# A change to a kernel

A Trainium2 kernel in raw Bass for eight cores. Each change is traced through the code before it is run; then its result is given, and at the end why.

## The inputs

From the reference program:

~~~python
kernel_name = 'mk_seq_preln_d1_jaxref_1024_10f608'
def setup_inputs(seed: int = 0):
    np.random.seed(seed)
    _w = jnp.asarray
    def _L0_attn_setup():
        import jax, jax.numpy as jnp
        import numpy as np
        DIM = 1024
        HEADS = 16
        DHEAD = 64
        INNER = HEADS * DHEAD
        B, N = (1, 2048)
        ROPE_BASE = 10000.0
        LN_EPS = 1e-05
        def rope_tables(seq_len, d, dtype):
            theta = 1.0 / ROPE_BASE ** (jnp.arange(0, d, 2, dtype=dtype) / d)
            pos = jnp.arange(seq_len, dtype=dtype)
            freqs = pos[:, None] * theta[None, :]
            emb = jnp.concatenate([freqs, freqs], axis=-1)
            return (jnp.cos(emb), jnp.sin(emb))
        def apply_rotary(x, cos, sin):
            x1, x2 = (x[..., ::2], x[..., 1::2])
            x_rot = jnp.stack([-x2, x1], axis=-1).reshape(x.shape)
            return x * cos + x_rot * sin
        key = jax.random.key(seed)
        ks = jax.random.split(key, 6)
        x = jax.random.normal(ks[0], (B, N, DIM), dtype=jnp.float32)
        gamma = jnp.ones((DIM,), dtype=jnp.float32)
        Wq = jax.random.normal(ks[1], (DIM, INNER), dtype=jnp.float32) * 0.02
        Wkv = jax.random.normal(ks[2], (DIM, 2 * INNER), dtype=jnp.float32) * 0.02
        W_bilinear = jnp.eye(DHEAD, dtype=jnp.float32)[None] + jax.random.normal(ks[3], (HEADS, DHEAD, DHEAD), dtype=jnp.float32) * 0.02
        Wo = jax.random.normal(ks[4], (INNER, DIM), dtype=jnp.float32) * 0.02
        return {'x': x, 'gamma': gamma, 'Wq': Wq, 'Wkv': Wkv, 'W_bilinear': W_bilinear, 'Wo': Wo}
    _L0_attn_in = _L0_attn_setup()
    def _L0_ffn_setup():
        import jax, jax.numpy as jnp
        import numpy as np
        B, S, D, H, E, K = (4, 1024, 1024, 2048, 8, 2)
        key = jax.random.key(seed)
        ks = jax.random.split(key, 5)
        s = 0.02
        return {'x': jax.random.normal(ks[0], (B, S, D), jnp.float32), 'W1': jax.random.normal(ks[1], (E, H, D), jnp.float32) * s, 'b1': jnp.zeros((E, H), jnp.float32), 'W2': jax.random.normal(ks[2], (E, D, H), jnp.float32) * s, 'b2': jnp.zeros((E, D), jnp.float32), 'Wg': jax.random.normal(ks[3], (E, D), jnp.float32) * s, 'bg': jnp.zeros((E,), jnp.float32)}
    _L0_ffn_in = _L0_ffn_setup()
    _d = {
        "L0_attn_x": _L0_attn_in["x"],
        "L0_attn_gamma": _L0_attn_in["gamma"],
        "L0_attn_Wq": _L0_attn_in["Wq"],
        "L0_attn_Wkv": _L0_attn_in["Wkv"],
        "L0_attn_W_bilinear": _L0_attn_in["W_bilinear"],
        "L0_attn_Wo": _L0_attn_in["Wo"],
        "L0_ffn_W1": _L0_ffn_in["W1"],
        "L0_ffn_b1": _L0_ffn_in["b1"],
        "L0_ffn_W2": _L0_ffn_in["W2"],
        "L0_ffn_b2": _L0_ffn_in["b2"],
        "L0_ffn_Wg": _L0_ffn_in["Wg"],
        "L0_ffn_bg": _L0_ffn_in["bg"],
    }
    _x0 = _d["L0_attn_x"]
    _d["L0_attn_x"] = jax.random.normal(jax.random.fold_in(jax.random.key(seed), 1), (4, 4096, 1024), dtype=_x0.dtype)
    del _x0
    return _d
~~~

## The kernel

This version passes the check below. Parts that the changes do not touch are left out, as marked.

~~~python
import itertools
import numpy as np
import ml_dtypes
from contextlib import ExitStack
import concourse.bass as bass
import concourse.mybir as mybir
from concourse.bass_utils import run_bass_kernel_spmd
F32 = mybir.dt.float32
BF16 = mybir.dt.bfloat16
U32 = mybir.dt.uint32
AF = mybir.ActivationFunctionType
ALU = mybir.AluOpType
AX = mybir.AxisListType
SEQ = 4096
OWN = 2048
D = 1024
# ... lines 17 to 19 left out
HID = 2048
NEXP = 8
EPS = 1e-5
SHIFT = 40.0
CAP = 640
NJ = CAP // 128
NY = 4
# ... lines 27 to 32 stand in the diff
SBUF_BYTES = 207 * 1024
class Arena:
    def __init__(self, nc, st):
        self.words = SBUF_BYTES // 4
        self.t = st.enter_context(nc.sbuf_tensor("arena", [128, self.words], F32))
        self.off = 0
        self.marks = []
    def _alloc(self, bytes_pp):
        off = (self.off + 63) // 64 * 64
        assert off + bytes_pp <= SBUF_BYTES, f"arena overflow: {off}+{bytes_pp}"
        self.off = off + bytes_pp
        return off
    def f32(self, cols, rows=128):
        off = self._alloc(cols * 4)
        return self.t[0:rows, off // 4: off // 4 + cols]
    def bf16(self, cols, rows=128):
        off = self._alloc(cols * 2 + (cols * 2) % 4)
        nw = (cols * 2 + 3) // 4
        return self.t[0:rows, off // 4: off // 4 + nw].bitcast(BF16)[:, 0:cols]
    def u32(self, cols):
        return self.f32(cols).bitcast(U32)
# ... lines 54 to 56 left out
        self.off = self.marks.pop()
# ... lines 58 to 64 left out
def build_nc():
# ... lines 66 to 76 left out
    b2 = dt("b2", [NEXP, D], F32, kind="ExternalInput").ap()
# ... lines 78 to 89 left out
    xbuf = dt("xbuf", [NEXP * OWN, XW // 2], F32).ap()
    aod = dt("aod", [7, 128, OWN], BF16).ap()
    w1h = dt("w1h", [NEXP, 128, 8 * HID], BF16).ap()
    w2h = dt("w2h", [NEXP, 128, 16 * D], BF16).ap()
    out = dt("out", [OWN + CAP, D], F32, kind="ExternalOutput").ap()
    with ExitStack() as st:
        S = Sems(nc, st)
        A = Arena(nc, st)
        PB = st.enter_context(nc.psum_tensor("PB", [128, 4096], F32))
        pb = [PB[:, i * 512:(i + 1) * 512] for i in range(8)]
# ... lines 100 to 102 left out
        c_ones128b = A.bf16(128)
# ... lines 104 to 109 left out
        c_iota = A.f32(40)
        c_tok = A.u32(16)
# ... lines 112 to 115 left out
        s_bias = A.f32(NPAIR)
        s_nm = A.f32(4)
        s_bv = A.f32(16, rows=1)
# ... lines 119 to 124 stand in the diff
        a_wk = A.bf16(D)
        a_wq = A.bf16(D)
        a_wv = A.bf16(2 * D)
        a_raw = [A.bf16(512) for _ in range(3)]
        a_t1 = [A.bf16(512) for _ in range(3)]
        a_sw = [A.bf16(512) for _ in range(3)]
        a_qr = [A.bf16(512) for _ in range(2)]
        a_sqk = [A.bf16(512) for _ in range(4)]
        a_sqq = [A.bf16(512) for _ in range(4)]
# ... lines 134 to 148 left out
        A.off = base + 135 * KB
        a_xnT = A.bf16(8 * SEQ).rearrange("p (d t) -> p d t", t=SEQ)
        A.off = base
# ... lines 152 to 155 left out
        A.off = base + 131 * KB
# ... lines 157 to 161 left out
        f_ms = A.bf16(128)
# ... lines 163 to 170 left out
        f_cnt = A.f32(2)
# ... lines 172 to 176 left out
        A.off = base + 135 * KB
        a_aoT = A.bf16(8 * OWN)
        xr_w = A.f32(16 * XW // 2)
        f_xr = xr_w.bitcast(BF16).rearrange("p (m f) -> p m f", f=XW)
        f_tail = xr_w.rearrange("p (m f) -> p m f", f=XW // 2)[:, :, D // 2:D // 2 + 4]
        assert A.off <= SBUF_BYTES, A.off
        A.off = base + 99 * KB
        f_w1 = [A.bf16(8 * HID), None]
        A.off = base + 49 * KB
        f_w2 = [A.bf16(16 * D), None]
# ... lines 187 to 192 stand in the diff
        assert A.off <= p_off + NP * 2048
        A.off = k1_off
        n_x += [A.f32(D) for _ in range(2)]
        A.off = v1_off
        n_x += [A.f32(D) for _ in range(4)]
        assert A.off <= v1_end
# ... lines 199 to 281 left out
        UNITS = len(unit_no)
# ... lines 283 to 289 left out
                evac[u] = "fe", n_fe
        def emptied(e, q, kind, i):
            sem, count = evac[unit_no[q, kind, i]]
# ... lines 293 to 299 stand in the diff
        def pieces_of(q):
            for kind, i in units_of(q) if q < 8 else units_of_end():
                for piece in range(pieces_in(kind, i)):
                    yield kind, i, piece, piece == pieces_in(kind, i) - 1
        def piece_count(q):
            return sum(1 for _ in pieces_of(q))
# ... lines 306 to 312 left out
        def piece_pe(e, q, kind, i, piece, last):
# ... lines 314 to 316 left out
            bank = pb[6 + u % 2]
# ... lines 318 to 333 left out
            elif kind == "v":
# ... lines 335 to 338 left out
                for d in (piece % 4 * 2, piece % 4 * 2 + 1):
                    for h in range(2):
                        tok = tile * 128 + h * 64
# ... lines 342 to 369 left out
            if last:
                r.then_inc(S["fu"], 1)
        def weights_dve(e, q):
            gam = c_gamma.unsqueeze(2).broadcast_to((128, 8, 128))
            for k, (w, name) in enumerate(((a_wq, "wq"), (a_wk, "wk"))):
                e.wait_ge(S[name], 16 * (q + 1))
                w3 = w.rearrange("p (d f) -> p d f", d=8)
                e.tensor_tensor(out=w3, in0=w3, in1=gam, op=ALU.mult).then_inc(S["wsc"], 1)
# ... lines 378 to 385 left out
        def unit_dve(e, q, kind, i):
# ... lines 387 to 393 left out
            bank = pb[6 + u % 2]
# ... lines 395 to 433 left out
        def turn_dve(e, q, kind, i, toks):
# ... lines 435 to 441 left out
            if kind == "r":
# ... lines 443 to 449 left out
                elif q:
                    e.wait_ge(S["fu"], unit_no[q - 1, "n", 1] + 1)
                e.tensor_tensor(out=a_sqk[i % 4], in0=a_kT[q % 2][:, toks],
                                in1=a_kT[q % 2][:, toks], op=ALU.mult).then_inc(S["sqk"], 1)
            else:
                if 4 * q + i >= 2:
                    pq, pi = (4 * q + i - 2) // 4, (4 * q + i - 2) % 4
                    e.wait_ge(S["fu"], unit_no[pq, "b", pi] + 1)
                e.tensor_tensor(out=a_qr[i % 2], in0=a_t1[n % 3], in1=a_sw[n % 3],
                                op=ALU.add).then_inc(S["qr"], 1)
        def swap_dma(e, q, kind, i):
# ... lines 461 to 468 left out
            even, odd, _ = swap_sems(n)
# ... lines 470 to 487 left out
        def end_piece_pe(e, kind, i, piece, bank):
            m, oh = i // 2, i % 2
            if kind == "o":
# ... lines 491 to 495 left out
                for h in range(2):
                    tok = piece * OWN + m * 128 + h * 64
# ... lines 498 to 501 left out
            if kind == "l":
                e.wait_ge(S["quo"], 29 + m // 4)
                for h in range(2):
                    tok = 7 * OWN + m * 128 + h * 64
# ... lines 506 to 526 left out
            po = bank[:, 0:32]
            e.matmul(po, c_tri, f_ms[:, g * 32:(g + 1) * 32], start=True, stop=False)
            for m in range(4 * g):
                e.matmul(by_tile(po), c_ones128b,
                         f_ms[:, m * 8:(m + 1) * 8].unsqueeze(1).broadcast_to((128, 4, 8)),
                         start=False, stop=False)
            for t in range(3):
                m = 4 * g + t
# ... lines 535 to 540 stand in the diff
                                 start=(m == 0), stop=(m == 15))
            return r
        def end_unit_dve(e, kind, i):
# ... lines 544 to 554 left out
            bank = pb[6 + u % 2]
            if kind == "o":
                m, oh = i // 2, i % 2
                half = r_x[m % NR][:, oh * 512:(oh + 1) * 512]
                if oh == 0:
                    e.wait_ge(S[f"rx{m % NR}"], 16 * (m // NR + 1))
                e.wait_ge(S["fu"], u + 1)
                e.tensor_tensor(out=half, in0=half, in1=bank, op=ALU.add).then_inc(S["fe"], 1)
            elif kind == "l":
                m, oh = i // 2, i % 2
                half = r_x[m % NR][:, oh * 512:(oh + 1) * 512]
                emptied(e, 8, "o", i)
                e.wait_ge(S["fu"], u + 1)
                e.tensor_tensor(out=half, in0=half, in1=bank, op=ALU.add).then_inc(S["fe"], 1)
# ... lines 569 to 571 left out
                e.bn_stats(f_st[m % 2][:, oh * 6:oh * 6 + 6], half).then_inc(S["lst"], 1)
# ... lines 573 to 578 left out
            elif kind == "g":
                sl = slice(i * 8, (i + 1) * 8)
                e.wait_ge(S["fu"], u + 1)
                e.tensor_tensor(out=f_lg[:, sl], in0=bank[:, 0:8], in1=c_bg,
                                op=ALU.add).then_inc(S["fe"], 1)
                emptied(e, 8, "g", i)
# ... lines 585 to 587 left out
                if i % 4 == 3:
                    choose_dve(e, i // 4)
            else:
# ... lines 591 to 599 stand in the diff
                                op=ALU.add).then_inc(S["fe"], 1)
# ... lines 601 to 607 stand in the diff
            v, half, z, s1, s2 = f_rt[0], f_rt[1], f_rt[2:6], f_rt[6], f_rt[7]
            done = 12 * c
            if k == 0:
# ... lines 611 to 613 left out
                e.tensor_scalar(out=v, in0=f_mv[c % 2][:, 1:8:2], scalar1=EPS, scalar2=None,
                                op0=ALU.add).then_inc(S["lrt"], 1)
                e.wait_ge(S["lrt"], done + 1)
                e.tensor_scalar(out=half.bitcast(U32), in0=v.bitcast(U32), scalar1=1,
                                scalar2=None, op0=ALU.logical_shift_right).then_inc(S["lrt"], 1)
                e.wait_ge(S["lrt"], done + 2)
                e.tensor_scalar(out=z[0].bitcast(U32), in0=half.bitcast(U32), scalar1=-1.0,
                                scalar2=GUESS, op0=ALU.mult, op1=ALU.add).then_inc(S["lrt"], 1)
# ... lines 622 to 624 left out
            e.wait_ge(S["lrt"], done)
            e.tensor_tensor(out=s1, in0=v, in1=z[k - 1], op=ALU.mult).then_inc(S["lrt"], 1)
            e.wait_ge(S["lrt"], done + 1)
            e.scalar_tensor_tensor(out=s2, in0=s1, scalar=-1.0, in1=z[k - 1], op0=ALU.mult,
                                   op1=ALU.mult).then_inc(S["lrt"], 1)
            e.wait_ge(S["lrt"], done + 2)
            e.scalar_tensor_tensor(out=z[k], in0=s2, scalar=3.0 * factor * factor, in1=z[k - 1],
                                   op0=ALU.add, op1=ALU.mult).then_inc(S["lrt"], 1)
        def apply_end_dve(e, m):
            e.wait_ge(S["lrt"], 12 * (m // 4) + 12)
            k = m % 4
            e.tensor_scalar(out=f_xr[:, m, 0:D], in0=r_x[m % NR],
                            scalar1=f_mv[m // 4 % 2][:, 2 * k:2 * k + 1],
                            scalar2=f_rt[5][:, k:k + 1], op0=ALU.subtract,
                            op1=ALU.mult).then_inc(S["lap"], 1)
        def choose_dve(e, g):
            m0, c0 = 4 * g, 32 * g
# ... lines 642 to 651 left out
            e.tensor_tensor(out=by_tile(f_m2[:, csl]), in0=it, in1=over8(f_e[:, 16 + m0:20 + m0]),
                            op=ALU.is_equal).then_inc(S["gm"], 1)
            e.wait_ge(S["gm"], g + 1)
            e.tensor_tensor(out=f_ms[:, csl], in0=f_m1[:, csl], in1=f_m2[:, csl],
                            op=ALU.add).then_inc(S["gms"], 1)
        def weigh_dve(e, g):
# ... lines 658 to 660 left out
            e.tensor_scalar(out=f_ex[:, m0:m0 + 4], in0=f_dl[:, m0:m0 + 4], scalar1=1.0,
                            scalar2=None, op0=ALU.add).then_inc(S["gw"], 1)
# ... lines 663 to 665 left out
            e.tensor_tensor(out=f_w[:, w2c], in0=f_w[:, w1c], in1=f_dl[:, m0:m0 + 4],
                            op=ALU.mult).then_inc(S["gw"], 1)
# ... lines 668 to 672 left out
        def place_dve(e, g):
            m0, csl = 4 * g, slice(32 * g, 32 * g + 32)
            emptied(e, 8, "p", g)
            for k, mk in enumerate((f_m1, f_m2)):
                n = g * 2 + k
                e.tensor_tensor(out=f_pr, in0=f_p2, in1=mk[:, csl], op=ALU.mult).then_inc(
                    S["gpr"], 1)
                e.wait_ge(S["gpr"], n + 1)
                e.tensor_reduce(f_df[:, 4 * k:4 * k + 4], by_tile(f_pr), axis=AX.X,
                                op=ALU.add).then_inc(S["gdf"], 1)
# ... lines 683 to 685 left out
        def turned_act(e, m):
            u = unit_no[8, "x", m]
            e.wait_ge(S["fu"], u + 1)
            if m >= 2:
                e.wait_ge(S["fu"], unit_no[8, "g", m - 2] + 1)
# ... lines 691 to 696 left out
        def shift_dve(e, q, u, bank):
            def v(k):
                return s_bv[0:1, k:k + 1]
            e.tensor_reduce(s_bv[0:1, 0:2], bank[0:1, 0:256].rearrange("p (k t) -> p k t", k=2),
                            axis=AX.X, op=ALU.max).then_inc(S["fe"], 1)
# ... lines 702 to 709 left out
            for k in range(2):
                y, done = v(4 + 3 * k), 10 * q + 3 + 3 * k
# ... lines 712 to 770 left out
        def first_values_pe(e, tile):
            j, half = tile // 2, tile % 2
# ... lines 773 to 1003 left out
        def attn_act(e):
# ... lines 1005 to 1007 left out
            for n in range(1024):
# ... lines 1009 to 1012 left out
                if n >= NP:
                    e.wait_ge(S["av"], n - NP + 1)
# ... lines 1015 to 1022 left out
            e.wait_ge(S["av"], 1024)
            e.wait_ge(S["ss"], 256)
            e.wait_ge(S["quo"], 31)
            e.activation(out=a_av, in_=pb[4], func=AF.Copy).then_inc(S["aex"], 1)
            e.wait_ge(S["cast"], 16 * 16 * NEXP)
            e.dma_start(out=f_w2[0], in_=w2h[0]).then_inc(S["wa2"], 16)
# ... lines 1029 to 1035 left out
        def divide_dve(e, c, k):
            p, qc = c // 4, c % 4
            if k == 0:
                e.wait_ge(S["av"], 32 * (c + 1))
                if c:
                    e.wait_ge(S["quo"], c)
                if c < 31:
                    e.tensor_copy(a_av, pb[4]).then_inc(S["aev"], 1)
                e.wait_ge(S["ss"], 8 * (c + 1))
                e.tensor_copy(a_rec[64:128, :], pb[5][0:64, :]).then_inc(S["sx"], 1)
                e.wait_ge(S["sx"], c + 1)
                e.tensor_tensor(out=a_rec[64:128, :], in0=a_rec[64:128, :], in1=pb[5][64:128, :],
                                op=ALU.add).then_inc(S["sev"], 1)
# ... lines 1049 to 1065 left out
            if c >= 27:
                dst = a_aoT[:, p * OWN + qc * 512:p * OWN + (qc + 1) * 512]
                if c == 27:
                    e.wait_ge(S["fu"], unit_no[7, "z", 0] + 1)
# ... lines 1070 to 1074 left out
            e.tensor_tensor(out=dst, in0=a_av, in1=a_rec, op=ALU.mult).then_inc(S["quo"], 1)
        def attn_dve(e):
            for p in range(NPAIR):
                if p < 7:
                    weights_dve(e, p + 1)
# ... lines 1080 to 1085 stand in the diff
                    c = n // 32 - 1
                    if off == 20:
                        values_weights_dve(e, p + 1)
                    if c >= 0 and n % 32 in divide_at(c):
                        divide_dve(e, c, divide_at(c).index(n % 32))
                    for kind, i, piece, last in steps[off]:
                        if last and p < 7:
                            unit_dve(e, p + 1, kind, i)
                        elif last:
                            end_unit_dve(e, kind, i)
            rest = [(kind, i) for kind, i, piece, last in left if last]
            early = [k for k, (kind, i) in enumerate(rest) if kind == "l" and i >= 24][0]
# ... lines 1098 to 1103 left out
        def attn_sp(e):
# ... lines 1105 to 1126 left out
            e.wait_ge(S["fu"], unit_no[7, "z", 0] + 1)
# ... lines 1128 to 1130 left out
            for m in range(16):
                if m == 4:
                    e.wait_ge(S["av"], 7 * 128)
                    e.wait_ge(S["cast"], 16 * 16 * NEXP)
                    e.dma_start(out=f_w1[0], in_=w1h[0]).then_inc(S["wa1"], 16)
                emptied(e, 8, "l", 2 * m + 1)
                e.dma_start(out=out[m * 128:(m + 1) * 128, :], in_=r_x[m % NR]).then_inc(
                    S[f"ow{m % NR}"], 16)
                if m + NR < 16:
                    e.wait_ge(S["lap"], m + 1)
# ... lines 1141 to 1146 stand in the diff
        def end_pool(e):
            e.wait_ge(S["fu"], unit_no[7, "n", 1] + 1)
            e.dma_start(out=r_wo, in_=wo[:]).then_inc(S["wo"], 16)
            e.wait_ge(S["fill"], 16 * NEXP)
            e.wait_ge(S["gtok"], 1)
            for g in range(4):
                e.wait_ge(S["lap"], 4 * (g + 1))
                e.wait_ge(S["gw"], 4 * (g + 1))
# ... lines 1155 to 1167 stand in the diff
                attn_sp(e)
            def pool(e):
                e.dma_start(out=c_wbt, in_=wbt2[:]).then_inc(S["wbt"], 16)
# ... lines 1171 to 1174 left out
                for q in range(1, NPAIR):
                    weights_pool(e, q)
                    e.wait_ge(S["fu"], unit_no[q - 1, "n", 1] + 1)
# ... lines 1178 to 1194 left out
            blk.sync(sp)
            blk.gpsimd(pool)
            blk.scalar(act)
# ... lines 1198 to 1219 stand in the diff
        g_comb = A.f32(128)
        g_comb2 = A.f32(128)
        A.off = base + 135 * KB
        g_lnT = A.bf16(8 * OWN)
        g_hT = A.bf16(16 * 512)
        g_b2 = [A.f32(D) for _ in range(2)]
        g_t = A.f32(D)
# ... lines 1227 to 1245 stand in the diff
        def uses(b, n):
            return (n + NY - 1 - b) // NY
        def slots_pool(e, cap):
            for ex in range(NEXP):
                for j in range(NJ):
                    k = ex * NJ + j
                    e.wait_ge(S["yb"], k + 1)
                    if j == 0:
                        for b in range(NY):
                            e.wait_ge(S[f"ysc{b}"], 16 * uses(b, k))
                        if ex == 0:
                            stored(e)
                    rows = 128 if j < 4 else cap - 512
                    e.indirect_dma_start(
                        out=out[:], out_offset=bass.IndirectOffsetOnAxis(
                            ap=f_tok[ex % 2][0:rows, j:j + 1], axis=0),
                        in_=f_y[k % NY][0:rows, :], in_offset=None,
# ... lines 1263 to 1272 stand in the diff
            for d in range(8):
                r = e.transpose(pbV[k % 2][:, d * rows:(d + 1) * rows],
                                f_rowb[0:rows, j, d * 128:(d + 1) * 128],
                                c_ident[0:rows, 0:rows])
            r.then_inc(S["xtr"], 1)
        def turn_slots_act(e, ex, j, cap):
            k = ex * NJ + j
            rows = 128 if j < 4 else cap - 512
            e.wait_ge(S["xtr"], k + 1)
            if j == 0 and ex:
                e.wait_ge(S["hmm"], 32 * ex)
            e.activation(out=f_xT[:, 0:8 * cap].rearrange("p (d c) -> p d c", d=8)[
                :, :, j * 128:j * 128 + rows],
# ... lines 1286 to 1301 stand in the diff
                        if g == 0 and hf == 0 and ex:
                            e.wait_ge(S["ymm"], 2 * NJ * ex)
# ... lines 1304 to 1312 stand in the diff
                    e.dma_start(out=f_w1[ex % 2], in_=w1h[ex + 2]).then_inc(
# ... lines 1314 to 1390 stand in the diff
                    for oh in range(2):
                        k = t * 2 + oh
                        e.wait_ge(S["ymm"], k + 1)
                        src, at = pb[4 + k % 4][0:rows, :], slice(0, rows)
                        if rows == 64:
                            at = slice(oh * 64, (oh + 1) * 64)
                            src = pb[4 + k % 4][at, :]
# ... lines 1398 to 1410 stand in the diff
                    S["drs"], 16)
            e.wait_ge(S["gtr"], 16)
            for ex in range(NEXP):
                if ex >= 2:
                    e.wait_ge(S["dyev"], 32 * (ex - 1))
                e.dma_start(out=g_b2[ex % 2],
                            in_=b2[ex:ex + 1, :].broadcast_to((128, D))).then_inc(
                                S[f"db2{ex % 2}"], 16)
            for m in range(16):
                e.wait_ge(S["dyev"], 7 * 32 + 2 * (m + 1))
                e.dma_start(out=out[m * 128:(m + 1) * 128, :], in_=g_res[m]).then_inc(
# ... lines 1422 to 1428 stand in the diff
                e.wait_ge(S["dyev"], ex * 32)
                e.dma_start(out=f_w2[0], in_=w2t[ex]).then_inc(S["dw2"], 16)
        def dense_act(e):
            for ex in range(NEXP):
                for tc in range(4):
                    for hf in range(16):
                        n = (ex * 4 + tc) * 16 + hf
                        e.wait_ge(S["dhmm"], n + 1)
                        if hf == 0 and n:
                            e.wait_ge(S["dymm"], (ex * 4 + tc) * 8)
                        e.activation(out=g_hT[:, hf * 512:(hf + 1) * 512], in_=pb[hf % 4],
                                     func=AF.Relu,
                                     bias=c_b1[:, ex * 16 + hf:ex * 16 + hf + 1]).then_inc(
# ... lines 1442 to 1448 stand in the diff
                for d in range(8):
                    r = e.transpose(pbT[:, d * 128:(d + 1) * 128],
                                    f_xr[:, m, d * 128:(d + 1) * 128], c_ident)
                r.then_inc(S["gtr"], 1)
            for ex in range(NEXP):
                if ex:
                    e.wait_ge(S["dw1"], 16 * ex)
                else:
                    e.wait_ge(S["wa1"], 16)
                for tc in range(4):
# ... lines 1459 to 1474 left out
                    elif tc == 0:
                        e.wait_ge(S["wa2"], 16)
# ... lines 1477 to 1490 left out
        def dense_dve(e):
# ... lines 1492 to 1495 left out
            e.tensor_tensor(out=by_tile(g_comb2), in0=by_tile(f_m2), in1=w2b,
                            op=ALU.mult).then_inc(S["dc"], 1)
            e.wait_ge(S["dc"], 1)
            e.tensor_tensor(out=g_comb, in0=g_comb, in1=g_comb2, op=ALU.add).then_inc(S["dc"], 1)
# ... lines 1500 to 1505 left out
            for ex in range(NEXP):
                for m in range(16):
                    for oh in range(2):
# ... lines 1509 to 1516 left out
                        e.tensor_tensor(out=g_t[:, oh * 512:(oh + 1) * 512],
                                        in0=g_b2[ex % 2][:, oh * 512:(oh + 1) * 512],
                                        in1=pb[4 + (m * 2 + oh) % 4],
                                        op=ALU.add).then_inc(S["dyb"], 1)
                        e.wait_ge(S["dyb"], k + 1)
                        e.scalar_tensor_tensor(
# ... lines 1523 to 1526 left out
                            op0=ALU.mult, op1=ALU.add).then_inc(S["dyev"], 1)
# ... lines 1528 to 1607 left out
def make_in_maps(L0_attn_x, L0_attn_gamma, L0_attn_Wq, L0_attn_Wkv, L0_attn_W_bilinear,
                 L0_attn_Wo, L0_ffn_W1, L0_ffn_b1, L0_ffn_W2, L0_ffn_b2, L0_ffn_Wg,
                 L0_ffn_bg):
    C = np.ascontiguousarray
    x = np.asarray(L0_attn_x, dtype=np.float32)
    consts = _host_constants()
    A = np.asarray(L0_attn_W_bilinear, np.float32).transpose(0, 2, 1)
    wb_half = C(A.transpose(1, 0, 2).reshape(64, H * DH))
    wbt2 = np.concatenate([wb_half, wb_half], axis=0)
    shared = dict(
# ... lines 1618 to 1631 left out
        b2=C(np.asarray(L0_ffn_b2, np.float32)),
# ... lines 1633 to 1664 left out
~~~

## The check

Each version is built for the chip and then run in the instruction-level simulator with its race detector on. The run must end, and the outputs must be finite and agree with the reference within bounds. A version can fail by a data race, a semaphore race, a deadlock, NaN or inf, wrong values, a read of memory that it has not written, or a refusal by the build. The simulator fills memory that was never written with NaN and refuses most reads of bytes that still belong to an earlier tile.

## Change 1, to the kernel above

~~~diff
--- before.py
+++ after.py
@@ -27,6 +27,7 @@
 XW = D + 8
 NP = 11
 VT = 256
+EARLY = 256
 NR = 6
 KB = 1024
 GUESS = 1593424000.0
@@ -119,6 +120,8 @@
         n_st = [A.f32(12) for _ in range(4)]
         n_mv = [A.f32(4) for _ in range(4)]
         n_rs = [A.f32(6) for _ in range(4)]
+        f_pad = A.f32(8)
+        f_tot = A.f32(8)
         base = A.off = (A.off + 63) // 64 * 64
         a_cos = A.bf16(SEQ)
         a_sin = A.bf16(SEQ)
@@ -187,6 +190,22 @@
         A.off = base + 135 * KB
         f_w1[1] = A.bf16(8 * HID)
         f_w2[1] = A.bf16(16 * D)
+        A.off = base
+        f_xT = A.bf16(8 * CAP)
+        f_hT = A.bf16(16 * CAP)
+        f_y = [A.f32(D) for _ in range(NY)]
+        f_b2 = [[None, None], [None, A.f32(512)]]
+        assert A.off <= base + 49 * KB
+        A.off = base + 81 * KB
+        f_rows = A.f32(NJ * XW // 2)
+        f_rowb = f_rows.bitcast(BF16).rearrange("p (j f) -> p j f", f=XW)
+        f_rowt = f_rows.rearrange("p (j f) -> p j f", f=XW // 2)[:, :, D // 2:D // 2 + 4]
+        f_b2[0] = [A.f32(512) for _ in range(2)]
+        f_b2[1][0] = A.f32(512)
+        f_tok = [A.u32(NJ) for _ in range(2)]
+        f_wsel = [A.f32(NJ) for _ in range(2)]
+        f_wtmp = A.f32(NJ)
+        assert A.off <= base + 99 * KB
         A.off = p_off
         n_xn = [A.bf16(D) for _ in range(4)]
         n_x = [A.f32(D) for _ in range(3)]
@@ -293,7 +312,7 @@
             e.wait_ge(S[sem], count)
         FILLED = [off for off in range(6, 126) if off % 32 not in (1, 2)]
         WORK = {"b": 2.0, "n": 2.0, "t": 2.5, "z": 1.5, "w": 1.0, "r": 0.5, "s": 0.5}
-        FILLED_END = [off for off in range(21, 128) if off % 32 not in (1, 2, 3)]
+        FILLED_END = [off for off in range(20, 128) if off % 32 not in (1, 2, 3)]
         COST = {"o": 1.0, "l": 1.0, "x": 0.7, "g": 0.4, "w": 1.0, "p": 2.0, "e": 0.2, "a": 0.2}
         def pieces_in(kind, i):
             return {"k": 8, "q": 8, "v": 8, "o": 7, "x": 4, "g": 4, "w": i}.get(kind, 1)
@@ -535,6 +554,10 @@
                 r = e.matmul(by_tile(bank[:, (t + 1) * 8:32]), c_ones128b,
                              f_ms[:, m * 8:(m + 1) * 8].unsqueeze(1).broadcast_to(
                                  (128, 3 - t, 8)), start=False, stop=(t == 2))
+            if g == 2:
+                for m in range(12):
+                    r = e.matmul(bank[:, 32:40], c_ones128b, f_ms[:, m * 8:(m + 1) * 8],
+                                 start=(m == 0), stop=(m == 11))
             if g == 3:
                 for m in range(16):
                     r = e.matmul(bank[:, 32:40], c_ones128b, f_ms[:, m * 8:(m + 1) * 8],
@@ -591,9 +614,18 @@
                 if i == 3:
                     weigh_dve(e, i)
                 e.wait_ge(S["fu"], u + 1)
+                if i == 2:
+                    e.wait_ge(S["gz"], 1)
+                    e.tensor_scalar(out=f_tot[:, 0:1], in0=bank[:, 32:33], scalar1=-1.0,
+                                    scalar2=float(EARLY), op0=ALU.mult,
+                                    op1=ALU.add).then_inc(S["gpx"], 1)
+                    e.wait_ge(S["gpx"], 1)
+                    e.tensor_scalar(out=f_pad[:, 0:1], in0=f_tot[:, 0:1], scalar1=0.0,
+                                    scalar2=None, op0=ALU.max).then_inc(S["gpad"], 1)
                 if i == 3:
-                    e.tensor_reduce(f_cnt[:, 0:1], bank[:, 32:40], axis=AX.X,
-                                    op=ALU.max).then_inc(S["gcn"], 1)
+                    e.wait_ge(S["gio"], 1)
+                    e.tensor_tensor(out=f_tot, in0=bank[:, 32:40], in1=f_pad,
+                                    op=ALU.add).then_inc(S["gtt"], 1)
                 if i:
                     e.wait_ge(S["gpr"], 2 * i)
                 e.tensor_tensor(out=f_p2, in0=bank[:, 0:32], in1=c_iota[:, 8:40],
@@ -601,7 +633,16 @@
                 place_dve(e, i)
                 if i < 3:
                     weigh_dve(e, i)
-                else:
+                if i == 2:
+                    e.wait_ge(S["gpad"], 1)
+                    emptied(e, 8, "p", 2)
+                    e.tensor_scalar(out=c_iota[:, 8:40:8], in0=c_iota[:, 8:40:8],
+                                    scalar1=f_pad[:, 0:1], scalar2=None,
+                                    op0=ALU.add).then_inc(S["gio"], 1)
+                if i == 3:
+                    e.wait_ge(S["gtt"], 1)
+                    e.tensor_reduce(f_cnt[:, 0:1], f_tot, axis=AX.X,
+                                    op=ALU.max).then_inc(S["gcn"], 1)
                     e.wait_ge(S["gcn"], 1)
                     e.tensor_copy(f_flag, f_cnt[:, 0:1]).then_inc(S["flag"], 1)
         def root_end_dve(e, c, k):
@@ -1080,6 +1121,7 @@
                 else:
                     e.wait_ge(S["fu"], unit_no[7, "z", 0] + 1)
                     e.tensor_copy(f_tail[:, :, 0].bitcast(U32), c_tok).then_inc(S["gtok"], 1)
+                    e.memset(f_pad, 0.0).then_inc(S["gz"], 1)
                 steps, left = filling(p)
                 for off in range(128):
                     n = p * 128 + off
@@ -1141,6 +1183,18 @@
                     e.wait_ge(S[f"ow{m % NR}"], 16 * (m // NR + 1))
                     e.dma_start(out=r_x[m % NR], in_=x_roll[(m + NR) * 128:(m + NR + 1) * 128, :]
                                 ).then_inc(S[f"rx{m % NR}"], 16)
+            e.wait_ge(S["sc"], 16 * 24)
+            e.wait_ge(S["av"], 1024)
+            e.dma_start(out=f_rows.rearrange("p (j f) -> p j f", f=XW // 2)[:, 0:EARLY // 128, :],
+                        in_=xbuf[0:EARLY, :].rearrange("(j p) f -> p j f", p=128)).then_inc(
+                            S["rowa"], 16)
+            for oh in range(2):
+                e.dma_start(out=f_b2[0][oh],
+                            in_=b2[0:1, oh * 512:(oh + 1) * 512].broadcast_to((128, 512))
+                            ).then_inc(S["b20"], 16)
+        def scattered(e):
+            e.wait_ge(S["sc"], 16 * 24)
+            e.wait_ge(S["sc3"], 16 * 8)
         def stored(e):
             for b in range(NR):
                 e.wait_ge(S[f"ow{b}"], 16 * ((16 + NR - 1 - b) // NR))
@@ -1155,13 +1209,13 @@
                 e.wait_ge(S["gdu"], 2 * (g + 1))
                 for m in range(4 * g, 4 * g + 4):
                     for k in range(2):
-                        if g < 3 and m:
-                            e.wait_ge(S["sc"], 16 * (2 * m + k))
+                        if g < 3 and 2 * m + k >= 2:
+                            e.wait_ge(S["sc"], 16 * (2 * m + k - 1))
                         e.indirect_dma_start(
                             out=xbuf[:], out_offset=bass.IndirectOffsetOnAxis(
                                 ap=f_du[k][:, m:m + 1], axis=0),
                             in_=xr_w[:, m * XW // 2:(m + 1) * XW // 2],
-                            in_offset=None).then_inc(S["sc"], 16)
+                            in_offset=None).then_inc(S["sc" if g < 3 else "sc3"], 16)
         with nc.Block("attn") as blk:
             def sp(e):
                 begin_sp(e)
@@ -1198,22 +1252,6 @@
             blk.tensor(pe)
             blk.vector(dve)
         A.off = base
-        f_xT = A.bf16(8 * CAP)
-        f_hT = A.bf16(16 * CAP)
-        f_y = [A.f32(D) for _ in range(NY)]
-        f_b2 = [[None, None], [None, A.f32(512)]]
-        assert A.off <= base + 49 * KB
-        A.off = base + 81 * KB
-        f_rows = A.f32(NJ * XW // 2)
-        f_rowb = f_rows.bitcast(BF16).rearrange("p (j f) -> p j f", f=XW)
-        f_rowt = f_rows.rearrange("p (j f) -> p j f", f=XW // 2)[:, :, D // 2:D // 2 + 4]
-        f_b2[0] = [A.f32(512) for _ in range(2)]
-        f_b2[1][0] = A.f32(512)
-        f_tok = [A.u32(NJ) for _ in range(2)]
-        f_wsel = [A.f32(NJ) for _ in range(2)]
-        f_wtmp = A.f32(NJ)
-        assert A.off <= base + 99 * KB
-        A.off = base
         g_res = [A.f32(D) for _ in range(12)]
         A.off = base + 81 * KB
         g_res += [A.f32(D) for _ in range(4)]
@@ -1227,19 +1265,21 @@
         assert A.off <= SBUF_BYTES, A.off
         def slots_sp(e, cap):
             part = cap - 512
-            e.wait_ge(S["sc"], 16 * 32)
+            scattered(e)
             for ex in range(NEXP):
                 if ex:
                     e.wait_ge(S["xtr"], NJ * ex)
-                    e.wait_ge(S["wsel"], ex)
-                e.dma_start(out=f_rows.rearrange("p (j f) -> p j f", f=XW // 2)[:, 0:4, :],
-                            in_=xbuf[ex * OWN:ex * OWN + 512, :].rearrange(
-                                "(j p) f -> p j f", p=128)).then_inc(S["rows"], 16)
+                    e.wait_ge(S["wsel"], ex + 1)
+                first = 0 if ex else EARLY
+                e.dma_start(out=f_rows.rearrange("p (j f) -> p j f", f=XW // 2)[
+                    :, first // 128:4, :],
+                    in_=xbuf[ex * OWN + first:ex * OWN + 512, :].rearrange(
+                        "(j p) f -> p j f", p=128)).then_inc(S["rows"], 16)
                 e.dma_start(out=f_rows.rearrange("p (j f) -> p j f", f=XW // 2)[0:part, 4, :],
                             in_=xbuf[ex * OWN + 512:ex * OWN + cap, :]).then_inc(S["rows"], 16)
                 if ex >= 2:
                     e.wait_ge(S["ya"], 2 * NJ * (ex - 1))
-                for oh in range(2):
+                for oh in range(2 if ex else 0):
                     e.dma_start(out=f_b2[ex % 2][oh],
                                 in_=b2[ex:ex + 1, oh * 512:(oh + 1) * 512].broadcast_to(
                                     (128, 512))).then_inc(S[f"b2{ex % 2}"], 16)
@@ -1263,10 +1303,17 @@
                         compute_op=ALU.add).then_inc(S[f"ysc{k % NY}"], 16)
             for b in range(NY):
                 e.wait_ge(S[f"ysc{b}"], 16 * uses(b, NEXP * NJ))
+        def group(ex, g, cap):
+            first = cap // 2 if ex else EARLY
+            return (first, cap - first) if g else (0, first)
         def turn_slots_pe(e, ex, j, cap):
             k = ex * NJ + j
             rows = 128 if j < 4 else cap - 512
-            if j == 0:
+            if k == 0:
+                e.wait_ge(S["rowa"], 16)
+            elif k == EARLY // 128:
+                e.wait_ge(S["rows"], 32)
+            elif j == 0:
                 e.wait_ge(S["rows"], 32 * (ex + 1))
             if k >= 2:
                 e.wait_ge(S["xev"], k - 1)
@@ -1286,16 +1333,19 @@
                 in_=pbV[k % 2][:, 0:8 * rows].rearrange("p (d c) -> p d c", d=8),
                 func=AF.Copy).then_inc(S["xev"], 1)
         def slots_act(e, cap):
-            half = cap // 2
             stored(e)
-            for j in range(NJ):
+            for j in range(EARLY // 128):
                 turn_slots_act(e, 0, j, cap)
-            e.wait_ge(S["fu"], UNITS)
-            e.wait_ge(S["sc"], 16 * 32)
-            e.dma_start(out=f_w1[1], in_=w1h[1]).then_inc(S["wb1"], 16)
-            e.dma_start(out=f_w2[1], in_=w2h[1]).then_inc(S["wb2"], 16)
             for ex in range(NEXP):
                 for g in range(2):
+                    c0, width = group(ex, g, cap)
+                    if ex == 0 and g == 1:
+                        for j in range(EARLY // 128, NJ):
+                            turn_slots_act(e, 0, j, cap)
+                        e.wait_ge(S["fu"], UNITS)
+                        scattered(e)
+                        e.dma_start(out=f_w1[1], in_=w1h[1]).then_inc(S["wb1"], 16)
+                        e.dma_start(out=f_w2[1], in_=w2h[1]).then_inc(S["wb2"], 16)
                     for hf in range(16):
                         n = (ex * 2 + g) * 16 + hf
                         e.wait_ge(S["hmm"], n + 1)
@@ -1304,9 +1354,9 @@
                             if ex + 1 < NEXP:
                                 e.dma_start(out=f_w2[(ex + 1) % 2], in_=w2h[ex + 1]).then_inc(
                                     S["wb2" if ex % 2 == 0 else "wa2"], 16)
-                        c = hf * cap + g * half
-                        e.activation(out=f_hT[:, c:c + half],
-                                     in_=pb[n % 4][:, 0:half], func=AF.Relu,
+                        c = hf * cap + c0
+                        e.activation(out=f_hT[:, c:c + width],
+                                     in_=pb[n % 4][:, 0:width], func=AF.Relu,
                                      bias=c_b1[:, ex * 16 + hf:ex * 16 + hf + 1]).then_inc(
                                          S["h"], 1)
                 if ex + 2 < NEXP:
@@ -1314,77 +1364,102 @@
                         S["wa1" if ex % 2 == 0 else "wb1"], 16)
                 for j in range(NJ if ex + 1 < NEXP else 0):
                     turn_slots_act(e, ex + 1, j, cap)
+        def first_layer_pe(e, ex, g, cap):
+            c0, width = group(ex, g, cap)
+            for hf in range(16):
+                n = (ex * 2 + g) * 16 + hf
+                if n >= 4:
+                    e.wait_ge(S["h"], n - 3)
+                for d in range(8):
+                    r = e.matmul(
+                        pb[n % 4][:, 0:width],
+                        f_w1[ex % 2][:, d * HID + hf * 128:d * HID + (hf + 1) * 128],
+                        f_xT[:, d * cap + c0:d * cap + c0 + width],
+                        start=(d == 0), stop=(d == 7))
+                r.then_inc(S["hmm"], 1)
+        def second_layer_pe(e, ex, j, cap):
+            done = (j + 1) * 128 <= group(ex, 0, cap)[1]
+            e.wait_ge(S["h"], ex * 32 + (16 if done else 32))
+            if j == 4 and cap == 576:
+                k = (ex * NJ + j) * 2
+                e.wait_ge(S["ya"], k - 2)
+                for hf in range(16):
+                    for oh in range(2):
+                        r = e.matmul(
+                            pb[4 + (k + oh) % 4][oh * 64:(oh + 1) * 64, :],
+                            f_hT[:, hf * cap + 512:(hf + 1) * cap],
+                            f_w2[ex % 2][:, hf * D + oh * 512:hf * D + (oh + 1) * 512],
+                            start=(hf == 0), stop=(hf == 15))
+                r.then_inc(S["ymm"], 2)
+                return
+            for oh in range(2):
+                k = (ex * NJ + j) * 2 + oh
+                if k >= 4:
+                    e.wait_ge(S["ya"], k - 3)
+                for hf in range(16):
+                    r = e.matmul(
+                        pb[4 + k % 4],
+                        f_hT[:, hf * cap + j * 128:hf * cap + (j + 1) * 128],
+                        f_w2[ex % 2][:, hf * D + oh * 512:hf * D + (oh + 1) * 512],
+                        start=(hf == 0), stop=(hf == 15))
+                r.then_inc(S["ymm"], 1)
         def slots_pe(e, cap):
-            half = cap // 2
+            early = EARLY // 128
             emptied(e, 8, "p", 3)
-            for j in range(NJ):
+            for j in range(early):
+                turn_slots_pe(e, 0, j, cap)
+            e.wait_ge(S["wa1"], 16)
+            e.wait_ge(S["xev"], early)
+            first_layer_pe(e, 0, 0, cap)
+            e.wait_ge(S["wa2"], 16)
+            for j in range(early):
+                second_layer_pe(e, 0, j, cap)
+            for j in range(early, NJ):
                 turn_slots_pe(e, 0, j, cap)
             for ex in range(NEXP):
                 wsem = "wb" if ex % 2 else "wa"
                 e.wait_ge(S[wsem + "1"], 16 * (ex // 2 + 1))
                 e.wait_ge(S["xev"], NJ * (ex + 1))
-                for g in range(2):
-                    for hf in range(16):
-                        n = (ex * 2 + g) * 16 + hf
-                        if n >= 4:
-                            e.wait_ge(S["h"], n - 3)
-                        for d in range(8):
-                            r = e.matmul(
-                                pb[n % 4][:, 0:half],
-                                f_w1[ex % 2][:, d * HID + hf * 128:d * HID + (hf + 1) * 128],
-                                f_xT[:, d * cap + g * half:d * cap + (g + 1) * half],
-                                start=(d == 0), stop=(d == 7))
-                        r.then_inc(S["hmm"], 1)
+                for g in range(2) if ex else (1,):
+                    first_layer_pe(e, ex, g, cap)
                 e.wait_ge(S[wsem + "2"], 16 * (ex // 2 + 1))
-                for j in range(NJ):
-                    e.wait_ge(S["h"], ex * 32 + (16 if (j + 1) * 128 <= half else 32))
-                    if j == 4 and cap == 576:
-                        k = (ex * NJ + j) * 2
-                        e.wait_ge(S["ya"], k - 2)
-                        for hf in range(16):
-                            for oh in range(2):
-                                r = e.matmul(
-                                    pb[4 + (k + oh) % 4][oh * 64:(oh + 1) * 64, :],
-                                    f_hT[:, hf * cap + 512:(hf + 1) * cap],
-                                    f_w2[ex % 2][:, hf * D + oh * 512:hf * D + (oh + 1) * 512],
-                                    start=(hf == 0), stop=(hf == 15))
-                        r.then_inc(S["ymm"], 2)
-                        continue
-                    for oh in range(2):
-                        k = (ex * NJ + j) * 2 + oh
-                        if k >= 4:
-                            e.wait_ge(S["ya"], k - 3)
-                        for hf in range(16):
-                            r = e.matmul(
-                                pb[4 + k % 4],
-                                f_hT[:, hf * cap + j * 128:hf * cap + (j + 1) * 128],
-                                f_w2[ex % 2][:, hf * D + oh * 512:hf * D + (oh + 1) * 512],
-                                start=(hf == 0), stop=(hf == 15))
-                        r.then_inc(S["ymm"], 1)
+                for j in range(0 if ex else early, NJ):
+                    second_layer_pe(e, ex, j, cap)
                     if ex + 1 < NEXP:
-                        if j == 1:
-                            e.wait_ge(S["h"], ex * 32 + 32)
-                            turn_slots_pe(e, ex + 1, 0, cap)
-                        elif j in (2, 3):
-                            turn_slots_pe(e, ex + 1, 2 * j - 3, cap)
-                            turn_slots_pe(e, ex + 1, 2 * j - 2, cap)
+                        e.wait_ge(S["h"], ex * 32 + 32)
+                        if ex:
+                            turns = {1: (0,), 2: (1, 2), 3: (3, 4)}.get(j, ())
+                        else:
+                            turns = {2: (0, 1), 3: (2, 3, 4)}.get(j, ())
+                        for i in turns:
+                            turn_slots_pe(e, ex + 1, i, cap)
+        def tails(e, ex, j0, j1, n):
+            e.tensor_copy(f_tok[ex % 2][:, j0:j1], f_rowt[:, j0:j1, 0].bitcast(U32)).then_inc(
+                S["tok"], 1)
+            e.scalar_tensor_tensor(out=f_wtmp[:, j0:j1], in0=f_rowt[:, j0:j1, 1],
+                                   scalar=float(ex), in1=f_rowt[:, j0:j1, 2], op0=ALU.is_equal,
+                                   op1=ALU.mult).then_inc(S["wt"], 1)
+            e.wait_ge(S["wt"], n)
+            e.tensor_tensor(out=f_wsel[ex % 2][:, j0:j1], in0=f_wtmp[:, j0:j1],
+                            in1=f_rowt[:, j0:j1, 3], op=ALU.add).then_inc(S["wsel"], 1)
         def slots_dve(e, cap):
             stored(e)
             for ex in range(NEXP):
-                e.wait_ge(S["rows"], 32 * (ex + 1))
-                if ex >= 2:
-                    for b in range(NY):
-                        e.wait_ge(S[f"ysc{b}"], 16 * uses(b, NJ * (ex - 1)))
-                e.tensor_copy(f_tok[ex % 2], f_rowt[:, :, 0].bitcast(U32)).then_inc(S["tok"], 1)
-                e.scalar_tensor_tensor(out=f_wtmp, in0=f_rowt[:, :, 1], scalar=float(ex),
-                                       in1=f_rowt[:, :, 2], op0=ALU.is_equal,
-                                       op1=ALU.mult).then_inc(S["wt"], 1)
-                e.wait_ge(S["wt"], ex + 1)
-                e.tensor_tensor(out=f_wsel[ex % 2], in0=f_wtmp, in1=f_rowt[:, :, 3],
-                                op=ALU.add).then_inc(S["wsel"], 1)
+                if ex == 0:
+                    e.wait_ge(S["rowa"], 16)
+                    tails(e, 0, 0, EARLY // 128, 1)
+                else:
+                    e.wait_ge(S["rows"], 32 * (ex + 1))
+                    if ex >= 2:
+                        for b in range(NY):
+                            e.wait_ge(S[f"ysc{b}"], 16 * uses(b, NJ * (ex - 1)))
+                    tails(e, ex, 0, NJ, ex + 2)
                 e.wait_ge(S[f"b2{ex % 2}"], 32 * (ex // 2 + 1))
                 for j in range(NJ):
                     t = ex * NJ + j
+                    if t == EARLY // 128:
+                        e.wait_ge(S["rows"], 32)
+                        tails(e, 0, t, NJ, 2)
                     if t >= NY:
                         e.wait_ge(S[f"ysc{t % NY}"], 16 * (t // NY))
                     rows = 128 if j < 4 else cap - 512
@@ -1398,13 +1473,15 @@
                         e.tensor_tensor(out=f_y[t % NY][0:rows, oh * 512:(oh + 1) * 512],
                                         in0=f_b2[ex % 2][oh][at, :],
                                         in1=src, op=ALU.add).then_inc(S["ya"], 1)
-                    e.wait_ge(S["wsel"], ex + 1)
+                    e.wait_ge(S["wsel"], 1 if t < EARLY // 128 else ex + 2)
                     e.wait_ge(S["ya"], 2 * t + 2)
                     e.tensor_scalar(out=f_y[t % NY][0:rows, :], in0=f_y[t % NY][0:rows, :],
                                     scalar1=f_wsel[ex % 2][0:rows, j:j + 1], scalar2=None,
                                     op0=ALU.mult).then_inc(S["yb"], 1)
         def dense_sp(e):
             stored(e)
+            e.wait_ge(S["rowa"], 16)
+            e.wait_ge(S["b20"], 32)
             e.wait_ge(S["fu"], UNITS)
             for m in range(16):
                 e.dma_start(out=g_res[m], in_=out[m * 128:(m + 1) * 128, :]).then_inc(
@@ -1422,7 +1499,7 @@
                     S["dout"], 16)
             e.wait_ge(S["dout"], 16 * 16)
         def dense_pool(e):
-            e.wait_ge(S["sc"], 16 * 32)
+            scattered(e)
             for ex in range(1, NEXP):
                 e.wait_ge(S["dh"], ex * 64)
                 e.dma_start(out=f_w1[0], in_=w1t[ex]).then_inc(S["dw1"], 16)
@@ -1442,7 +1519,7 @@
                                          S["dh"], 1)
         def dense_pe(e):
             emptied(e, 8, "p", 3)
-            e.wait_ge(S["sc"], 16 * 32)
+            scattered(e)
             for m in range(16):
                 if m:
                     e.wait_ge(S["dlev"], m)
~~~

### Trace

1. Hunks in order.
- `EARLY = 256`; `f_pad`, `f_tot` (8 f32 columns each) before `base`.
- `f_xT`, `f_hT`, `f_y`, `f_b2`, `f_rows`, `f_tok`, `f_wsel`, `f_wtmp` are named earlier, at the same offsets.
- `FILLED_END` starts at 20.
- Unit "p" 2 gets 12 count matmuls in columns 32:40 of its bank. DVE makes a pad and adds it to `c_iota[:, 8:40:8]`. Unit 3's total uses the pad. Semaphores `gz`, `gpx`, `gpad`, `gio`, `gtt`.
- `attn_sp` reads 256 rows of `xbuf` and `b2` row 0 early (`rowa`, `b20`).
- `end_pool`: the throttle wait falls by one DMA; group 3 increments `sc3`.
- `scattered` replaces waits for `sc` at 512.
- Expert 0 runs in groups of 256 and `cap - 256`, with split tails, turns and second layer; `wsel`/`wt` counts move by one.
- The dense path waits `rowa`, `b20`.

2. Pad arithmetic. The 12 matmuls of ones by `f_ms` tiles 0..11 put expert counts on every partition. Then `f_tot[:,0:1]` = 256 − count of expert 0, and `f_pad[:,0:1]` = max(that, 0). The other seven columns are zero from `e.memset(f_pad, 0.0)`, waited by `gz`. Adding the pad to columns 8, 16, 24, 32 of `c_iota` raises expert 0's position for each of the four tiles of group 3, so group 3 lands at row 256 or later. The total in unit 3 includes the pad, so the capacity choice sees it.

3. Ordering on DVE for those. `gpx` is waited before the max, `gpad` before the iota update, `emptied(e, 8, "p", 2)` before it overwrites iota that `f_p2` read, `gio` before unit 3 reads pad and iota, and `gtt` before the reduce. Each operation has one PSUM input at most.
For PSUM, could `start=(m == 0)` on columns 32:40 hurt columns 0:32? The PSUM page of the Trainium skill says it clears the bits of the whole bank but not the data. The first group has issued `stop=(t == 2)` by then and adds no more. This closes.

4. Semaphore of the scatters. The printed lines are
`if g < 3 and 2 * m + k >= 2:` / `e.wait_ge(S["sc"], 16 * (2 * m + k - 1))`, then the DMA increments `sc` by 16 for groups 0..2.
Number the DMAs n = 2m + k.
- n = 0 and n = 1: no `sc` wait, both in flight.
- n = 2: waits `sc` ≥ 16, with up to 32 increments outstanding from DMAs 0 and 1.
- n = 3: waits 32, with DMAs 0, 1, 2 issued, 48 possible.
- n = 12: waits 176, with twelve issued, 192 possible.
- n = 23: waits 352, with 23 issued, 368 possible.
Which increments meet the wait at n = 2? DMA 0 alone, DMA 1 alone, or a mix of the two, such as eight from each.

5. Does something order DMA 1's increments after DMA 0's? Both are issued from GpSimd on one queue. The DMA page of the Trainium skill says issue on one queue does not order completion, and warns that two DMAs in flight on one semaphore can let such a wait pass before the earlier DMA has landed. Between the two issues stands no other wait: the `lap`, `gw` and `gdu` waits are per group.
The old line waited `16 * (2 * m + k)` from m = 1 on, the full count of everything issued, so only one set of increments could meet it. The unthrottled old group 3 was followed only by waits for 512, again the full count. The new wait is the first on `sc` for less than all that can be outstanding.

6. What does that wait protect? No data: it only limits descriptors in flight, and later readers wait for 384 (`sc`) and, in `scattered`, 128 (`sc3`), the full 24 and 8 DMAs. The numbers would therefore come out right, but the wait itself can be met by different increments. Moving group 3 to `sc3` separates the 384 wait from group 3's increments; nothing separates neighbouring DMAs inside groups 0..2.

7. Early read against group 3. `attn_sp` reads `xbuf[0:EARLY]` after `sc` ≥ 384 while the `sc3` scatters run. By step 2 those write expert 0 only at row 256 or later, and other experts at their own 2048-row regions. The bytes are disjoint. `fill` is waited in `end_pool` before any scatter, so unused rows hold the fill.
The destination, `f_rows` at base + 81 KB, takes 5·516·4 = 10,320 bytes. Its former attention tenants are in left-out lines. The DMA follows `av` ≥ 1024 and `emptied(e, 8, "l", 31)` on SP. Whether a tenant of group 3's work sits there cannot be settled.

8. Expert 0, first layer. Group 0 has columns 0..255 and group 1 has 320 or 384, both within 512. PE turns slots 0 and 1 on `rowa`, waits `xev` ≥ 2, runs n = 0..15, then second-layer tiles 0 and 1 after `h` ≥ 16. ACT reaches `h` 16 without turns 2..4, so there is no cycle. PE then turns 2 (`rows` ≥ 32), 3 and 4; ACT takes them at g = 1; `xev` ≥ 5 admits n = 16..31. Bank reuse is held by `h` ≥ n − 3.
ACT writes `f_hT` columns 256 on and PE's second-layer tiles 0 and 1 read 0..255: disjoint. The early `ymm` writes go to banks 4..7 after `h` ≥ 16, which follows ACT's `stored` and thus every "l" unit and its `quo` wait.

9. Later turns and counts. For ex = 0, `turns` gives (0, 1) at j = 2 and (2, 3, 4) at j = 3: all five. `wsel` reaches 2 after both tails of expert 0, so SP's wait `ex + 1` at ex = 1 is 2; expert 1 brings it to 3, and its multiply waits `ex + 2` = 3. `wt` waits 1, 2, then 3 agree. `b20` gets 32 from the early DMA, and the zero-trip loop at ex = 0 adds none; DVE's first wait is 32. At ex = 2 it is 64, met by the usual two.

10. Dense path. `g_res` overlays `f_rows` and `f_b2`; `dense_sp` waits `rowa` 16 and `b20` 32 first. `scattered` covers all 32 scatters before weight slots are overwritten. This closes.

11. Weighing. The data flow of the split expert holds on the printed lines. The one rule broken is the wait at n = 2 and its successors in `end_pool`: two DMAs share `sc`, and a wait for less than their sum follows. It is present on every run of the attention block, before the expert phase. A tenant under `f_rows` is possible but unseen. The forecast is a semaphore race on `sc`. It would fail to appear only if the detector treats increments from one GpSimd queue as ordered.

Verdict before the run: it fails with a semaphore race (chance of passing: 34 in 100).

### Result

The version failed with a semaphore race.

~~~text
SemaphoreRace: Pool (I-946) waits for semaphore $140 s_sc >= 16, which can be met by Pool (I-943) (incremented it to 16) and also by Pool (I-945) (incremented it to 32): on hardware the wait may pass after either.
~~~

## Trying a fix

Steps 4 and 5 found it. Scatters 0 and 1 (I-943, I-945) both raise sc, so I-946, scatter 2's wait for 16, can be met by either. Each of the two in flight needs its own semaphore, counted in full by every wait.

~~~diff
--- before.py
+++ after.py
@@ -1184,5 +1184,6 @@
                     e.dma_start(out=r_x[m % NR], in_=x_roll[(m + NR) * 128:(m + NR + 1) * 128, :]
                                 ).then_inc(S[f"rx{m % NR}"], 16)
-            e.wait_ge(S["sc"], 16 * 24)
+            e.wait_ge(S["sc"], 16 * 12)
+            e.wait_ge(S["scb"], 16 * 12)
             e.wait_ge(S["av"], 1024)
             e.dma_start(out=f_rows.rearrange("p (j f) -> p j f", f=XW // 2)[:, 0:EARLY // 128, :],
@@ -1194,5 +1195,6 @@
                             ).then_inc(S["b20"], 16)
         def scattered(e):
-            e.wait_ge(S["sc"], 16 * 24)
+            e.wait_ge(S["sc"], 16 * 12)
+            e.wait_ge(S["scb"], 16 * 12)
             e.wait_ge(S["sc3"], 16 * 8)
         def stored(e):
@@ -1210,11 +1212,12 @@
                 for m in range(4 * g, 4 * g + 4):
                     for k in range(2):
-                        if g < 3 and 2 * m + k >= 2:
-                            e.wait_ge(S["sc"], 16 * (2 * m + k - 1))
+                        if g < 3 and m:
+                            e.wait_ge(S[("sc", "scb")[k]], 16 * m)
                         e.indirect_dma_start(
                             out=xbuf[:], out_offset=bass.IndirectOffsetOnAxis(
                                 ap=f_du[k][:, m:m + 1], axis=0),
                             in_=xr_w[:, m * XW // 2:(m + 1) * XW // 2],
-                            in_offset=None).then_inc(S["sc" if g < 3 else "sc3"], 16)
+                            in_offset=None).then_inc(
+                                S[("sc", "scb")[k] if g < 3 else "sc3"], 16)
         with nc.Block("attn") as blk:
             def sp(e):
~~~

Before scatter (m, k) exactly m scatters have raised its semaphore, so the wait for 16 * m counts them all, and one scatter of the other k may still be in flight. `scattered` waits for 192 on both and 128 on sc3, which makes 32 scatters. The patch needs one more semaphore, likely made on first use. The stop may have hidden a race of the early read of xbuf with group 3, or a tenant under f_rows in left-out lines. Chance of passing: 66 in 100.

The patched version passed the check.

The run confirms that the race on `sc` is gone and that the count of 32 scatters holds (not run on a chip). The patch cures the fault: each wait inside groups 0 to 2 is a full count, and one scatter of the other k may still fly, so nothing of the change is given up. That semaphores are made on first use was a guess at left-out lines; the build accepted `scb`. Neither feared race showed in the early read.

## Why change 1 failed

The rule is that a wait for a count is sound when only one set of increments can meet it. It comes from the DMA page of the Trainium skill: one queue orders issue, not completion, and DMAs in flight on one semaphore can fill each other's count. The earlier kernel waited for `16 * (2 * m + k)`, the full count of everything issued.

On a chip the early pass lets the next scatter be issued while 16 increments, which may be spread over more than one earlier scatter, are still to come. `scattered` still waits for all 24 and 8, the early read for all 24, and group 3 runs eight unthrottled in both versions, so the printed code shows only the checker objecting (not run).

The trace in hindsight. Steps 4 and 5 decided it, and they hold: n = 12 (176 of 192) and n = 23 (352 of 368) recount correctly. The result settles the doubt in step 11 whether increments from one Pool queue count as ordered: they do not. Step 7's doubt about a former tenant under `f_rows` rests on left-out lines; the patched version keeps that early read, and the check found nothing there. Step 2's row bound also rests on the unprinted contents of `c_iota` and `c_tri`.

To carry over. When a throttle on DMAs sharing a semaphore is loosened so that more than one may be in flight, compare each wait's value with the full count of everything issued on that semaphore. If it is less, the uncounted increments must be ordered after the wait, or after the increments that it counts. Where they are ordered after neither, as here, give each in-flight slot its own semaphore, or go back to the full count and give up the looser throttle.
